# A change to a kernel

A Trainium2 kernel in raw Bass. Each change is traced through the code before it is run; then its result is given, and at the end why.

## The inputs

The reference program's inputs, by name, type and shape:

~~~text
x: float32 [12500, 16]
src: int32 [412500]
dst: int32 [412500]
edge_attr_16: float32 [412500, 16]
edge_attr_8: float32 [412500, 8]
node_vec1: float32 [12500, 1]
L0_gnn_W1: float32 [16, 256]
L0_gnn_b1: float32 [256]
L0_gnn_W2: float32 [256, 256]
L0_gnn_b2: float32 [256]
L0_gnn_root: float32 [16, 16]
L0_gnn_bias: float32 [16]
L0_gnn_gamma: float32 [16]
L0_gnn_beta: float32 [16]
L1_gnn_W_msg_tp: float32 [16, 8, 16]
L1_gnn_W_msg_lin: float32 [16, 16]
L1_gnn_W_upd_tp: float32 [16, 16, 16]
L1_gnn_W_upd_lin: float32 [16, 16]
~~~

## The kernel

This version passes the check below. Parts that the changes do not touch are left out, as marked.

~~~python
import math
from contextlib import ExitStack, contextmanager
import numpy as np
import concourse.bass as bass
from concourse import mybir
P = 128
D = 16
T = 8
GE = P * T
W = 2
WIDE = 4
ACT_TILES = 3
RING = 4
AHEAD = 3
TP = T - WIDE
TABLES = TP + 1
HR = P // D
HI = 2 * HR
# ... lines 19 to 21 left out
i32, i16 = mybir.dt.int32, mybir.dt.int16
# ... lines 23 to 25 left out
def need(engine, sem, count):
    if isinstance(count, int) and count <= 0:
        return
    engine.wait_ge(sem, count)
def each(engine, count, body, head=2, tail=0):
    for c in range(head):
        body(c, c % 2, c // 2)
    assert (count - head - tail) % 2 == 0
    with engine.Fori(0, (count - head - tail) // 2) as i:
        for u in range(head, head + 2):
            body(i * 2 + u, u % 2, i + u // 2)
    for c in range(count - tail, count):
        body(c, c % 2, c // 2)
def each_ring(engine, count, body, ring=4):
    for c in range(ring):
        body(c, c, 0)
    assert count % ring == 0
    with engine.Fori(0, (count - 2 * ring) // ring) as i:
        for u in range(ring):
            body(i * ring + (ring + u), u, i + 1)
    for u in range(ring):
        c = count - ring + u
        body(c, u, c // ring)
# ... lines 49 to 71 left out
        self.G = 2 * math.ceil((self.FULL + 1) / 2)
# ... lines 73 to 87 left out
def build(nc, x, src, dst, ea16, ea8, W1, b1, W2, b2, root, bias, gamma, beta,
          Wmsg, Wmsg_lin, Wupd, Wupd_lin, out):
    S = Shapes(x.shape[0], src.shape[0])
    with ExitStack() as ctx:
        def sb(name, shape, dt, c=ctx):
            return c.enter_context(nc.sbuf_tensor(name, shape, dt))
# ... lines 94 to 99 left out
        k.sums = [nc.dram_tensor(f"sums{t}", (S.N + P, D), f32, kind="Internal").ap()
# ... lines 101 to 108 left out
        k.trash = sb("trash", [P, 1], f32)
        k.weight = sb("weight", [P, 1], f32)
        k.weight25 = sb("weight25", [P, 1], f32)
        k.iota = sb("iota", [P, W * P], bf16)
# ... lines 113 to 118 left out
        k.bias = sb("biasb", [P, D], f32)
# ... lines 120 to 136 left out
        with semaphores(nc) as sem:
            setup(nc, S, k, sem, src, dst, x, W1, b1, W2, b2, root, bias, gamma, beta)
# ... lines 139 to 151 left out
def setup(nc, S, k, sem, src, dst, x, W1, b1, W2, b2, root, bias, gamma, beta):
    G, chunks = S.G, S.chunks
    CH = len(chunks)
    with ExitStack() as c:
        def sb(name, shape, dt):
            return c.enter_context(nc.sbuf_tensor(name, shape, dt))
        def ps(name):
            return c.enter_context(nc.psum_tensor(name, [P, 4, P], f32))
# ... lines 160 to 175 left out
        ps_s = [ps(f"ps_s{i}") for i in range(2)]
        tab_in = [[sem(f"tab_in{w}{i}") for i in range(CH)] for w in "ds"]
        rows_out = sem("rows_out")
# ... lines 179 to 197 left out
        def _(sp):
# ... lines 199 to 206 left out
            for i, (g0, n) in enumerate(chunks):
                sp.wait_ge(s_perm, i + 1)
                sp.dma_start(k.src_rows[g0:g0 + n, :],
                             perm[1][i][:, :, :].rearrange("g t p -> g (t p)")).then_inc(rows_out, 16)
                sp.wait_ge(d_perm, i + 1)
                sp.dma_start(k.dst_rows[g0:g0 + n, :],
                             perm[0][i][:, :, :].rearrange("g t p -> g (t p)")).then_inc(rows_out, 16)
            sp.wait_ge(stored, 32)
            sp.wait_ge(rows_out, 32 * CH)
        @block.gpsimd
        def _(pool):
# ... lines 218 to 229 left out
            pool.iota(iota_i[:, :], pattern=[[1, W * P]], base=0, channel_multiplier=0).then_inc(cst, 1)
            pool.iota(pidx_i[:, :], pattern=[[0, 1]], base=0, channel_multiplier=1).then_inc(cst, 1)
# ... lines 232 to 236 left out
            for i, (g0, n) in enumerate(chunks):
                pool.wait_ge(s_flt, i + 1)
                permute(1, i, s_perm)
                if i == CH - 1:
                    pool.wait_ge(reduced, CH)
                    last = flt[0][i]
# ... lines 243 to 250 left out
        def _(v):
# ... lines 252 to 266 left out
            def dst_out(i):
                g0, n = chunks[i]
                v.wait_ge(tr_d, i + 1)
                for h in range(2):
                    last = v.tensor_copy(k.dst[:, g0:g0 + n, 4 * h:4 * h + 4],
                                         ps_d[h][:, :, 0:n].rearrange("p t g -> p g t"))
                last.then_inc(ev_d, 1)
# ... lines 274 to 292 left out
            def body(ch, s, use):
                v.wait_ge(lin.done, ch + 1)
                y = lin.bank(s, 0)[:, :].rearrange("p (b w) -> p b w", w=2 * D)
                v.tensor_copy(rows[:, bass.ds(ch * T, T), D:2 * D], y[:, :, 0:D])
                v.tensor_tensor(k.agg[:, bass.ds(ch * T, T), :], y[:, :, D:2 * D],
                                k.bias[:, :].unsqueeze(1).broadcast_to([P, T, D]), ALU.add
                                ).then_inc(lin.taken, 1)
            each(v, S.NC, body, head=2 + S.NC % 2)
# ... lines 301 to 331 left out
        def _(a):
# ... lines 333 to 342 left out
            for i in range(CH):
                a.wait_ge(tab_in[1][i], landed(i))
                a.activation(flt[1][i][:, :], raw[1][i][:, :], ACT.Copy).then_inc(s_flt, 1)
            a.wait_ge(nodes.packed, nodes.ALL)
            a.activation(k.W2[:, :, :].rearrange("p j (o i) -> p j o i", i=D),
                         k.W2_io[:, :, :].rearrange("p j (i o) -> p j o i", o=D), ACT.Copy)
            norm.scalar(a)
            lin.scalar(a)
            for i, (g0, n) in enumerate(chunks):
                a.wait_ge(tr_s, i + 1)
                for h in range(2):
                    last = a.activation(k.src[:, g0:g0 + n, 4 * h:4 * h + 4],
                                        ps_s[h][:, :, 0:n].rearrange("p t g -> p g t"), ACT.Copy)
                last.then_inc(ev_s, 1)
        @block.tensor
        def _(pe):
# ... lines 359 to 362 left out
            for i, (g0, n) in enumerate(chunks):
                pe.wait_ge(s_flt, i + 1)
                need(pe, ev_s, i)
                for t in range(T):
                    last = pe.transpose(ps_s[t // 4][:, t % 4, 0:n], flt[1][i][:, t::T], k.ident[0:n, 0:n])
                last.then_inc(tr_s, 1)
# ... lines 369 to 372 left out
                for t in range(T):
                    last = pe.transpose(ps_d[t // 4][:, t % 4, 0:n], flt[0][i][:, t::T], k.ident[0:n, 0:n])
                last.then_inc(tr_d, 1)
            pe.wait_ge(ev_s, CH)
            for i, (g0, n) in enumerate(chunks):
                pe.wait_ge(diag_ready, i + 1)
                need(pe, vals_out, i - 1)
                pe.matmul(ps_s[i % 2][:, :, 0:n], k.ones[0:n, :], diag[i % 2][0:n, :, 0:n],
                          start=True, stop=True).then_inc(spread, 1)
class NodesIn:
    def __init__(self, nc, S, k, sem, c):
        def sb(name, shape, dt):
            return c.enter_context(nc.sbuf_tensor(name, shape, dt))
# ... lines 386 to 400 left out
    def load_weights(self, sp, b1, W2, b2, root, bias, gamma, beta):
# ... lines 402 to 411 left out
        for t, w in ((k.bias, bias), (k.gamma, gamma), (k.beta, beta)):
# ... lines 413 to 426 left out
def clear_tables(engine, S, k, zeroed):
    n = S.N * D // 125
    per = [(s, min(512, n - s)) for s in range(0, n, 512)]
    for t in range(TP):
        flat = k.sums[t][0:S.N, :].rearrange("a b -> (a b)").rearrange("(p f) -> p f", p=125)
        for s, m in per:
            engine.dma_start(flat[:, s:s + m], k.zeros[0:125, 0:m]).then_inc(zeroed, 16)
        engine.dma_start(k.sums[t][S.N:, :], k.zeros[:, 0:D]).then_inc(zeroed, 16)
    engine.wait_ge(zeroed, 16 * TP * (len(per) + 1))
class Norm:
    def __init__(self, nc, S, sem, c, name):
        def sb(n, shape):
            return c.enter_context(nc.sbuf_tensor(f"{name}_{n}", shape, f32))
# ... lines 440 to 443 left out
    def vector(self, v, link, x, h):
        def over(t):
            return t[:, :].unsqueeze(2).broadcast_to(self.shape)
        link(v.tensor_reduce(self.mean[:, :], x[:, :, :], X, ALU.add))
# ... lines 448 to 450 left out
        link(v.tensor_reduce(self.var[:, :], self.sq[:, :, :], X, ALU.add))
        v.tensor_scalar(self.var[:, :], self.var[:, :], 1.0 / D, LN_EPS,
                        ALU.mult, ALU.add).then_inc(self.var_ready, 1)
# ... lines 454 to 460 left out
class NodeLinear:
# ... lines 462 to 493 left out
    def copy(self, a, c, s):
        a.wait_ge(self.turned, c + 1)
        need(a, self.done, (c - 1) * self.pieces)
        a.activation(self.xT[s][:, :], self.ps_t[s][:, :], ACT.Copy).then_inc(self.copied, 1)
    def scalar(self, a):
        each(a, self.S.NC, lambda c, s, use: self.copy(a, c, s), head=2 + self.S.NC % 2)
# ... lines 500 to 506 left out
def set_windows(v, link, k, last, step):
    link(v.tensor_scalar_min(k.win[:, :], k.base[:, :], float(last)))
    v.tensor_copy(k.win_i[:, :], k.win[0:1, :])
    link(v.tensor_scalar_add(k.base[:, :], k.base[:, :], float(step)))
def layer0(nc, S, k, sem, c, ea16, n_passes):
    G = S.G
    def sb(name, shape, dt):
        return c.enter_context(nc.sbuf_tensor(name, shape, dt))
    def ps(name, shape, dt=f32):
        return c.enter_context(nc.psum_tensor(name, shape, dt))
# ... lines 517 to 521 left out
    idx = [sb(f"idx{r}", [P, T], i32) for r in range(RING)]
    xg = [sb(f"xg{r}", [P, T, 2 * D], f32) for r in range(RING)]
# ... lines 524 to 529 left out
    ps_e = ps("ps_e", [96, GE], bf16)
    ps_h = [ps(f"ps_h{j}", [P, 512]) for j in range(2)]
    ps_w = [ps(f"ps_w{u}", [P, 2, D, D]) for u in range(4)]
    ps_a = ps("ps_a", [P, W, 3, D])
    names = ("l0_dve ea_used e_hi e_res e_mid e_lo e_turned eT_ready hmm relued wmm multiplied "
             "reduced0 idx_ready msg_ready m_hi m_res m_mid m_lo hot_ready scattered ps_a_free added "
# ... lines 536 to 538 left out
    xg_in = [[sem(f"xg_in{r}{t}") for t in range(T)] for r in range(RING)]
    first_windows(nc, k, sem, c_ := ExitStack(), "l0", k.first)
    c_.close()
    with nc.Fori(0, n_passes) as _:
        with nc.Block() as block:
            @block.sync
            def _(sp):
                def load(g, s, use):
                    e0 = min(g * GE, S.E - GE) if isinstance(g, int) else sp.snap(g * GE)
                    need(sp, q["ea_used"], g - 1)
                    sp.dma_start(ea[s][:, :, :].rearrange("p t f -> p (t f)"),
                                 ea16[bass.ds(e0, GE), :].rearrange("(p t) f -> p (t f)", t=T)
                                 ).then_inc(ea_in[s], 16)
                each(sp, G, load, tail=2)
                clear_tables(sp, S, k, q["zeroed"])
            @block.gpsimd
            def _(pool):
                def gather(g, r, use):
                    pool.wait_ge(q["idx_ready"], g + 1)
                    need(pool, q["msg_ready"], g - RING + 1)
                    need(pool, q["wmm"], 4 * (g - 2) + 3)
                    pool.sem_inc(q["gathers_begun"], 1)
                    for t in range(T):
                        pool.indirect_dma_start(
                            xg[r][:, t, :], None, k.rows,
                            bass.IndirectOffsetOnAxis(ap=idx[r][:, t:t + 1], axis=0)
                        ).then_inc(xg_in[r][t], 16)
                each_ring(pool, G, gather, RING)
# ... lines 567 to 569 left out
            def _(a):
                def indices(g, r):
                    need(a, q["multiplied"], 4 * (g - RING + 1))
                    a.activation(idx[r][:, :], k.src[:, bass.ds(g, 1), :].rearrange("p g t -> p (g t)"),
                                 ACT.Copy).then_inc(q["idx_ready"], 1)
                def edges_hi(g, s, use):
                    a.wait_ge(ea_in[s], 16 * (use + 1))
                    need(a, q["e_turned"], g)
                    a.activation(ea_parts[:, :, 0:3, :],
                                 ea[s][:, :, :].unsqueeze(2).broadcast_to([P, T, 3, D]),
                                 ACT.Copy).then_inc(q["e_hi"], 1)
                def edges_mid(g):
                    a.wait_ge(q["e_res"], g + 1)
                    a.activation(ea_parts[:, :, 3:5, :],
                                 ea_res[:, :, :].unsqueeze(2).broadcast_to([P, T, 2, D]),
                                 ACT.Copy).then_inc(q["e_mid"], 1)
                def edges_T(g, s):
                    a.wait_ge(q["e_turned"], g + 1)
                    need(a, q["hmm"], 4 * (g - 1))
                    a.activation(eT[s][:, :], ps_e[:, :], ACT.Copy).then_inc(q["eT_ready"], 1)
                def relu(c, s):
                    need(a, q["wmm"], 2 * (c - 1))
                    for j in range(2):
                        a.wait_ge(q["hmm"], 2 * c + j + 1)
                        a.activation(hT[s][:, j, :], ps_h[j][:, :], ACT.Relu,
                                     bias=k.b1[:, j:j + 1]).then_inc(q["relued"], 1)
                def msg_hi(g, s):
                    a.wait_ge(q["msg_ready"], g + 1)
                    need(a, q["scattered"], g - 1)
                    a.activation(parts[s][:, :, 0, :], msg[s][:, :, :], ACT.Copy).then_inc(q["m_hi"], 1)
                def msg_mid(g, s):
                    a.wait_ge(q["m_res"], g + 1)
                    a.activation(parts[s][:, :, 1, :], msg_res[:, :, :], ACT.Copy).then_inc(q["m_mid"], 1)
# ... lines 603 to 614 left out
                def body(g, r, lap):
                    ahead = not isinstance(g, int)
                    s = r % 2
                    if ahead or g + 1 < G:
                        relu(g * 2 + 2, 0)
                        relu(g * 2 + 3, 1)
                    if ahead or g + 2 < G:
                        edges_T(g + 2, s)
                    if ahead or g + AHEAD < G:
                        indices(g + AHEAD, (r + AHEAD) % RING)
                    if ahead or g + 3 < G:
                        edges_hi(g + 3, 1 - s, lap * (RING // 2) + (r + 3) // 2)
                    msg_hi(g, s)
                    msg_mid(g, s)
                    if ahead or g + 3 < G:
                        edges_mid(g + 3)
                each_ring(a, G, body, RING)
            @block.tensor
            def _(pe):
                def turn(g):
                    pe.wait_ge(q["e_lo"], g + 1)
                    need(pe, q["eT_ready"], g)
                    for t in range(T):
                        last = pe.transpose(ps_e[:, t * P:(t + 1) * P],
                                            ea_parts[:, t, :, :].rearrange("p a f -> p (a f)"),
                                            k.identb[:, :])
                    last.then_inc(q["e_turned"], 1)
# ... lines 642 to 649 left out
                def edge_weights(c, half, units):
                    pe.wait_ge(q["relued"], 2 * c + 2)
                    for u in units:
                        need(pe, q["multiplied"], 2 * c + u - 3)
                        bank = ps_w[2 * half + u]
                        for w in range(2):
                            col = (2 * u + w) * P
                            for j in range(2):
                                last = pe.matmul(bank[:, w, :, :].rearrange("p i o -> p (i o)"),
                                                 hT[half][:, j, col:col + P], k.W2[:, j, :],
                                                 start=(j == 0), stop=(j == 1))
                        last.then_inc(q["wmm"], 1)
                def scatter(g, s):
                    pe.wait_ge(q["m_lo"], g + 1)
                    pe.wait_ge(q["hot_ready"], g + 1)
                    need(pe, q["ps_a_free"], g)
                    for t in range(T):
                        for b in range(W):
                            last = pe.matmul(ps_a[:, b, :, :].rearrange("p a o -> p (a o)"),
                                             hot[s][:, t, b * P:(b + 1) * P],
                                             parts[s][:, t, :, :].rearrange("p a o -> p (a o)"),
                                             start=(t == 0 and b == 0), stop=(t == T - 1),
                                             skip_group_check=True)
                    last.then_inc(q["scattered"], 1)
# ... lines 674 to 676 left out
                def body(g, s, use):
                    ahead = not isinstance(g, int)
                    hidden(g * 2 + 1, g, 1, s)
                    edge_weights(g * 2, 0, (0, 1))
                    if ahead or g + 1 < G:
                        hidden(g * 2 + 2, g + 1, 0, 1 - s)
                    edge_weights(g * 2 + 1, 1, (0, 1))
                    if ahead or g + 2 < G:
                        turn(g + 2)
                    if ahead or g >= 1:
                        scatter(g - 1, 1 - s)
                each(pe, G, body, head=4, tail=2)
                scatter(G - 1, 1)
            @block.vector
            def _(v):
                link = chain(v, q["l0_dve"])
                set_windows(v, link, k, S.B, W)
                link(v.scalar_tensor_tensor(k.rel[:, :, :],
                                            k.win[:, :].unsqueeze(2).broadcast_to([P, G, T]), float(-P),
                                            k.dst[:, :, :], ALU.mult, ALU.add))
# ... lines 697 to 707 left out
                def unit(g, r, u, lap):
                    n = g * 4 + u
                    v.wait_ge(q["wmm"], n + 1)
                    for t in (2 * u, 2 * u + 1):
                        v.wait_ge(xg_in[r][t], 16 * (lap + 1))
                    need(v, q["reduced0"], n - 1)
                    v.tensor_tensor(prod[u % 2][:, :, :, :], ps_w[u][:, :, :, :],
                                    xg[r][:, 2 * u:2 * u + 2, 0:D].unsqueeze(2).broadcast_to([P, 2, D, D]),
                                    ALU.mult).then_inc(q["multiplied"], 1)
                def sum_unit(g, s, u):
                    n = g * 4 + u
                    v.wait_ge(q["multiplied"], n + 1)
                    v.tensor_reduce(msg[s][:, 2 * u:2 * u + 2, :],
                                    prod[u % 2][:, :, :, :], X,
                                    ALU.add).then_inc(q["reduced0"], 1)
                def add_bias(g, s, r):
                    v.wait_ge(q["reduced0"], g * 4 + 4)
                    v.tensor_tensor(msg[s][:, :, :], msg[s][:, :, :], xg[r][:, :, D:2 * D],
                                    ALU.add).then_inc(q["msg_ready"], 1)
# ... lines 727 to 735 left out
                def one_hot(g, s, tiles):
                    if tiles[0] == 0:
                        need(v, q["scattered"], g - 1)
                    for t in tiles:
                        last = v.tensor_scalar(hot[s][:, t, :], k.iota[:, :],
                                               k.rel[:, bass.ds(g, 1), t:t + 1].rearrange("p g t -> p (g t)"),
                                               None, ALU.is_equal)
                    if tiles[-1] == T - 1:
                        last.then_inc(q["hot_ready"], 1)
                def add_window(g):
                    v.wait_ge(q["scattered"], g + 1)
                    need(v, q["added"], g)
                    v.tensor_reduce(win_sum[:, :, :], ps_a[:, :, :, :].rearrange("p w a o -> p w o a"), X,
                                    ALU.add).then_inc(q["ps_a_free"], 1)
                    at = v.value_load(k.win_i[0:1, bass.ds(g, 1)], min_val=0, max_val=S.B)
                    v.wait_ge(q["ps_a_free"], g + 1)
                    v.tensor_tensor(k.agg[:, bass.ds(at, W), :], k.agg[:, bass.ds(at, W), :],
                                    win_sum[:, :, :], ALU.add).then_inc(q["added"], 1)
# ... lines 754 to 759 left out
                def body(g, r, lap):
                    ahead = not isinstance(g, int)
                    s = r % 2
                    unit(g, r, 0, lap)
                    unit(g, r, 1, lap)
                    sum_unit(g, s, 0)
                    unit(g, r, 2, lap)
                    sum_unit(g, s, 1)
                    unit(g, r, 3, lap)
                    sum_unit(g, s, 2)
                    sum_unit(g, s, 3)
                    add_bias(g, s, r)
                    if ahead or g + 3 < G:
                        edges_res(g + 3, 1 - s)
                    one_hot(g, s, (0, 1, 2, 3))
                    msg_residue(g, s)
                    one_hot(g, s, (4, 5, 6, 7))
                    msg_lo(g, s)
                    if ahead or g + 3 < G:
                        edges_lo(g + 3)
                    if ahead or g >= 1:
                        add_window(g - 1)
                each_ring(v, G, body, RING)
                add_window(G - 1)
                v.wait_ge(q["added"], G)
        clear_all(nc, [*q.values(), *ea_in, *(x for r in xg_in for x in r)])
def between(nc, S, k, sem, c, Wmsg, Wmsg_lin, Wupd_lin):
    def sb(name, shape, dt=f32):
        return c.enter_context(nc.sbuf_tensor(name, shape, dt))
# ... lines 789 to 791 left out
    t0, sums, mean, var = sb("bn_t0", [P, S.BP, D]), sb("bn_s", [P, D]), sb("bn_m", [P, D]), sb("bn_v", [P, D])
# ... lines 793 to 823 left out
    def _(v):
        link = chain(v, n["bt_dve"])
        valid = k.valid[:, :].unsqueeze(2).broadcast_to([P, S.BP, D])
        def over(t):
            return t[:, :].unsqueeze(1).broadcast_to([P, S.BP, D])
        agg = k.agg[:, :, :]
        link(v.tensor_tensor(t0[:, :, :], agg, valid, ALU.mult))
        v.tensor_reduce(sums[:, :], t0[:, :, :].rearrange("p b f -> p f b"), X, ALU.add).then_inc(n["bn_part"], 1)
# ... lines 832 to 836 left out
        v.tensor_reduce(sums[:, :], t0[:, :, :].rearrange("p b f -> p f b"), X, ALU.add).then_inc(n["bn_part"], 1)
        v.wait_ge(n["bn_sum"], 2)
        v.tensor_scalar(var[:, :], ps_m[:, 1, :], 1.0 / S.N, BN_EPS, ALU.mult, ALU.add).then_inc(n["bn_var"], 1)
# ... lines 840 to 843 left out
        link(v.tensor_tensor(agg, agg, over(k.beta), ALU.add))
        link(v.tensor_scalar_max(agg, agg, 0.0))
        link(v.tensor_tensor(k.x[:, :, :], k.x[:, :, :], agg, ALU.add))
        norm.vector(v, link, k.x, k.h)
        v.sem_inc(n["h1_ready"], 1)
        link(v.tensor_tensor(k.x[:, :, :], k.x[:, :, :], k.h[:, :, :], ALU.add))
        def body(c_, s, use):
            for j in range(2):
                piece, b0 = c_ * 2 + j, c_ * T + 4 * j
                v.wait_ge(n["q_hi"], piece + 1)
                need(v, n["q_lo"], piece - 1)
                y = lin.bank(s, j)[:, :].rearrange("p (b w) -> p b w", w=P)
                v.tensor_tensor(res[j][:, :, :], y, k.Q[:, bass.ds(b0, 4), 0, :],
                                ALU.subtract).then_inc(lin.taken, 1)
            for j in range(2):
                piece, b0 = c_ * 2 + j, c_ * T + 4 * j
                v.wait_ge(n["q_mid"], piece + 1)
                v.tensor_tensor(k.Q[:, bass.ds(b0, 4), 2, :], res[j][:, :, :],
                                k.Q[:, bass.ds(b0, 4), 1, :], ALU.subtract).then_inc(n["q_lo"], 1)
        each(v, S.NC, body, head=2 + S.NC % 2)
    @block.scalar
    def _(a):
        a.wait_ge(n["bd_in"], 16 * T)
        a.activation(bd_msg[:, :, :].rearrange("p b (h j) -> p b h j", j=J),
                     bd_jh[:, :, :].rearrange("p b (j h) -> p b h j", j=J),
                     ACT.Copy).then_inc(n["bd_turned"], 1)
# ... lines 870 to 872 left out
        def parts(c_, s, use):
            if not isinstance(c_, int) or c_ + 1 < S.NC:
                lin.copy(a, c_ + 1, 1 - s)
            for j in range(2):
# ... lines 877 to 879 left out
                a.activation(k.Q[:, bass.ds(b0, 4), 0, :], y, ACT.Copy).then_inc(n["q_hi"], 1)
            for j in range(2):
                piece, b0 = c_ * 2 + j, c_ * T + 4 * j
                a.wait_ge(lin.taken, piece + 1)
                a.activation(k.Q[:, bass.ds(b0, 4), 1, :], res[j][:, :, :], ACT.Copy).then_inc(n["q_mid"], 1)
        lin.copy(a, 0, 0)
        each(a, S.NC, parts, head=3 - S.NC % 2, tail=1)
    @block.tensor
    def _(pe):
        for r in range(2):
            pe.wait_ge(n["bn_part"], r + 1)
            pe.matmul(ps_m[:, r, :], k.ones[:, :], sums[:, :], start=True, stop=True).then_inc(n["bn_sum"], 1)
# ... lines 892 to 894 left out
def layer1(nc, S, k, sem, c, ea8, n_passes):
    G, J = S.G, ea8.shape[1]
    NORM = float(1.0 / np.float32(np.sqrt(D * J)))
    def sb(name, shape, dt):
        return c.enter_context(nc.sbuf_tensor(name, shape, dt))
    def ps(name, shape, dt=f32):
        return c.enter_context(nc.psum_tensor(name, shape, dt))
    ea = [sb(f"e8_{s}", [P, T, J], f32) for s in range(2)]
    dst_row = [sb(f"dst_row{s}", [P, GE], i16) for s in range(2)]
    src_row = [sb(f"src_row{s}", [P, TP, P], i16) for s in range(2)]
    hotT = [sb(f"hotT{s}", [P, GE], bf16) for s in range(2)]
    same = [sb(f"same{s}", [P, TP, P], bf16) for s in range(2)]
    q_win = [sb(f"q_win{s}", [P, 3 * P], bf16) for s in range(2)]
    node_id = sb("node_id", [P, G], f32)
    prod = [sb(f"prod1_{s}", [P, 4, D, J], f32) for s in range(2)]
    pre = [sb(f"pre{s}", [P, T, D], f32) for s in range(2)]
    msg = [sb(f"msg1_{s}", [P, T, D], f32) for s in range(2)]
    msg_res = sb("msg1_res", [P, TP, D], f32)
    NP = 3 * D + 1
    parts = [sb(f"parts1_{s}", [P, TP, 3 * (D + 1)], bf16) for s in range(2)]
    halves = [sb(f"halves{s}", [P, WIDE, D, 2], f32r) for s in range(2)]
    def part_of(s, a):
        return parts[s][:, :, :].rearrange("p t (f a) -> p t f a", a=3)[:, :, 0:D, a]
    total = [sb(f"total{s}", [P, TP, D], f32) for s in range(2)]
    gap = sb("gap", [P, G, TP], f32)
# ... lines 920 to 926 stand in the diff
    minus_col = sb("minus_col", [P, G, WIDE], f32)
    square = sb("square", [P, ACT_TILES, 2 * S.LC], bf16)
    src_r = sb("src_r", [P, G, WIDE], f32)
    hot_col = [sb(f"hot_col{s}", [P, WIDE, 2, S.LC], f32r) for s in range(2)]
    placed = [sb(f"placed{s}", [P, WIDE, HI, D, 2], f32r) for s in range(2)]
    acc = sb("acc_wide", [P, 4, S.LC], f32)
    ps_wide = ps("ps_wide", [P, 4, 512])
# ... lines 934 to 936 left out
    names = ("l1_dve l1_tables hotT_ready same_ready gathered mult1 red1 silu_ready n_hi n_res n_mid n_lo "
             "summed total_ready rowf_ready row_ready scatters_begun "
# ... lines 939 to 942 left out
    added = [sem(f"sum_added{t}") for t in range(TP)]
# ... lines 944 to 946 left out
    with nc.Block() as block:
        @block.gpsimd
        def _(pool):
            pool.iota(iota_col[:, :], pattern=[[1, 2 * S.LC]], base=0, channel_multiplier=0).then_inc(iota_set, 1)
            pool.wait_ge(iota_set, 1)
        @block.vector
        def _(v):
            link = chain(v, tables_dve)
            v.memset(acc[:, :, :], 0.0)
            v.tensor_scalar(gap[:, :, :], k.src[:, :, 0:TP], k.trash[:, 0:1], None, ALU.subtract)
            link(v.tensor_copy(src_i[:, :, :], k.src[:, :, TP:]))
            link(v.tensor_scalar(src_i[:, :, :], src_i[:, :, :], int(math.log2(HI)), None,
# ... lines 959 to 961 left out
            link(v.scalar_tensor_tensor(src_r[:, :, :], src_col[:, :, :], float(-HI), k.src[:, :, TP:],
                                        ALU.mult, ALU.add))
            for s in range(2):
                v.tensor_copy(parts[s][:, :, 3 * D:NP], k.weight[:, :].unsqueeze(1).broadcast_to([P, TP, 1])
                              ).then_inc(weights_set, 1)
            v.wait_ge(weights_set, 2)
    with nc.Fori(0, n_passes) as _:
        with nc.Block() as block:
            @block.sync
            def _(sp):
                sp.wait_ge(q["l1_tables"], 1)
                def load(g, s, use):
                    e0 = min(g * GE, S.E - GE) if isinstance(g, int) else g * GE
# ... lines 975 to 978 left out
                    at = sp.value_load(k.win_i[0:1, bass.ds(g, 1)], min_val=0, max_val=P * (S.BP - 1))
                    sp.dma_start(q_win[s][:, :], k.q_rows[bass.ds(at, P), :]
                                 ).then_inc(in_sems["win_in"][s], 16)
                    sp.dma_start(ea[s][:, :, :].rearrange("p t f -> p (t f)"),
                                 ea8[bass.ds(e0, GE), :].rearrange("(p t) f -> p (t f)", t=T)
                                 ).then_inc(in_sems["e8_in"][s], 16)
                    sp.dma_start(dst_row[s][:, :],
                                 k.dst_rows[bass.ds(g, 1), :].broadcast_to([P, GE])
                                 ).then_inc(in_sems["drow_in"][s], 16)
                    sp.dma_start(src_row[s][:, 0:TP, :].rearrange("p t f -> p (t f)"),
                                 k.src_rows[bass.ds(g, 1), 0:TP * P].broadcast_to([P, TP * P])
# ... lines 990 to 999 left out
                def body(g, s, use):
                    load(g, s, use)
                    if isinstance(g, int) and g == 1:
                        by_node(k.h_rows, k.h)
                    if isinstance(g, int) and g == 2:
                        by_node(k.x_rows, k.x)
                    if isinstance(g, int) and g == 3:
                        sp.wait_ge(q["by_node_out"], 64)
                        in_runs(k.hp, k.h_rows)
                        in_runs(k.xp, k.x_rows)
                each(sp, G, body, head=4, tail=2)
                table = k.sums[TP][0:HI * S.LO, :].rearrange("(c r) f -> c (r f)", r=HI)
# ... lines 1012 to 1014 left out
                             turned[:, 0:full, :, :].rearrange("p i r f -> p i (r f)")
                             ).then_inc(q["wt_stored"], 16)
                sp.dma_start(table[full * P:, :],
                             turned[0:n, i, :, :].rearrange("p r f -> p (r f)")).then_inc(q["wt_stored"], 16)
                sp.wait_ge(q["runs_in"], 64)
                sp.wait_ge(q["wt_stored"], 32)
            @block.vector
# ... lines 1022 to 1027 stand in the diff
                    v.wait_ge(in_sems["drow_in"][s], 16 * (use + 1))
                    need(v, q["gathered"], (g - 1) * 2)
                    v.tensor_scalar(hotT[s][:, :], dst_row[s][:, :], node_id[:, bass.ds(g, 1)], None,
                                    ALU.is_equal).then_inc(q["hotT_ready"], 1)
                def same_source(g, s, use):
                    v.wait_ge(in_sems["srow_in"][s], 16 * (use + 1))
                    need(v, q["summed"], g - 1)
                    for t in range(TP):
                        last = v.tensor_scalar(same[s][:, t, :], src_row[s][:, t, :],
                                               k.src[:, bass.ds(g, 1), t:t + 1].rearrange("p g t -> p (g t)"),
                                               None, ALU.is_equal)
                    last.then_inc(q["same_ready"], 1)
                def unit(g, s, u, use):
                    n = g * 2 + u
                    if u == 0:
                        v.wait_ge(in_sems["e8_in"][s], 16 * (use + 1))
                    v.wait_ge(q["gathered"], n + 1)
                    need(v, q["red1"], n - 1)
                    v.tensor_tensor(prod[u][:, :, :, :], ps_q[u][:, :, :, :],
                                    ea[s][:, 4 * u:4 * u + 4, :].unsqueeze(2).broadcast_to([P, 4, D, J]),
                                    ALU.mult).then_inc(q["mult1"], 1)
                def sum_unit(g, s, u):
# ... lines 1050 to 1053 left out
                    v.tensor_reduce(pre[s][:, 4 * u:4 * u + 4, :],
                                    prod[u][:, :, :, :], X,
                                    ALU.add).then_inc(q["red1"], 1)
                def residue(g, s):
                    v.wait_ge(q["n_hi"], g + 1)
                    need(v, q["n_lo"], g)
                    v.tensor_tensor(msg_res[:, :, :], msg[s][:, 0:TP, :], part_of(s, 0),
                                    ALU.subtract).then_inc(q["n_res"], 1)
                def half_low(g, s):
                    v.wait_ge(q["half_hi"], g + 1)
                    need(v, q["place_ready"], g - 1)
                    v.tensor_tensor(halves[s][:, :, :, 1], msg[s][:, TP:, :],
# ... lines 1066 to 1070 left out
                def columns(g, s):
                    need(v, q["wide_done"], g - 1)
                    for w in range(WIDE - ACT_TILES):
                        last = v.tensor_scalar(
                            hot_col[s][:, w, :, :].rearrange("p a b -> p (a b)"),
                            iota_col[:, :], src_col[:, bass.ds(g, 1), w], None, ALU.is_equal)
                    last.then_inc(q["col_ready"], 1)
                def place(g, s):
                    need(v, q["wide_done"], g - 1)
                    v.wait_ge(q["half_lo"], g + 1)
# ... lines 1081 to 1087 stand in the diff
                    last.then_inc(q["place_ready"], 1)
# ... lines 1089 to 1095 stand in the diff
                same_source(0, 0, 0)
                def body(g, s, use):
                    ahead = not isinstance(g, int)
                    unit(g, s, 0, use)
                    if ahead or g >= 1:
                        residue(g - 1, 1 - s)
                    sum_unit(g, s, 0)
                    if ahead or g + 1 < G:
                        one_hot(g + 1, 1 - s, use if s == 0 else use + 1)
                    unit(g, s, 1, use)
                    if ahead or g >= 1:
                        low(g - 1, 1 - s)
                        half_low(g - 1, 1 - s)
                    sum_unit(g, s, 1)
                    if ahead or g >= 2:
                        rows_to(g - 2, s)
                    if ahead or g >= 1:
                        place(g - 1, 1 - s)
                    if ahead or g >= 1:
                        columns(g - 1, 1 - s)
                    if ahead or g + 1 < G:
                        same_source(g + 1, 1 - s, use if s == 0 else use + 1)
                each(v, G, body, head=4, tail=2)
                residue(G - 1, 1)
                low(G - 1, 1)
                half_low(G - 1, 1)
                place(G - 1, 1)
                columns(G - 1, 1)
                rows_to(G - 2, 0)
                rows_to(G - 1, 1)
                v.wait_ge(q["wide_done"], G)
                v.tensor_tensor(acc[:, :, :], acc[:, :, :], ps_wide[:, :, 0:S.LC],
                                ALU.add).then_inc(q["acc_added"], 1)
                v.wait_ge(q["acc_added"], 1)
            @block.scalar
            def _(a):
# ... lines 1132 to 1137 left out
                def hi(g, s):
                    a.wait_ge(q["silu_ready"], g + 1)
                    need(a, q["summed"], g - 1)
                    a.activation(part_of(s, 0), msg[s][:, 0:TP, :], ACT.Copy).then_inc(q["n_hi"], 1)
                def half_high(g, s):
                    a.wait_ge(q["silu_ready"], g + 1)
                    need(a, q["place_ready"], g - 1)
                    a.activation(halves[s][:, :, :, 0], msg[s][:, TP:, :], ACT.Copy).then_inc(q["half_hi"], 1)
                def mid(g, s):
                    a.wait_ge(q["n_res"], g + 1)
                    a.activation(part_of(s, 1), msg_res[:, :, :], ACT.Copy).then_inc(q["n_mid"], 1)
                def total_out(g, s):
# ... lines 1150 to 1156 stand in the diff
                                 ).then_inc(q["row_ready"], 1)
                def squares(g):
                    need(a, q["wide_done"], g - 1)
                    need(a, q["col_ready_act"], g)
                    for n in range(ACT_TILES):
                        last = a.activation(square[:, n, :], iota_col[:, :], ACT.Square,
                                            bias=minus_col[:, bass.ds(g, 1), WIDE - ACT_TILES + n])
                    last.then_inc(q["squared"], 1)
                def columns(g, s):
                    a.wait_ge(q["squared"], g + 1)
                    a.activation(hot_col[s][:, WIDE - ACT_TILES:, :, :].rearrange("p w a b -> p (w a b)"),
                                 square[:, :, :].rearrange("p w b -> p (w b)"), ACT.Relu,
                                 bias=k.ones[:, 0:1], scale=-1.0).then_inc(q["col_ready_act"], 1)
                def body(g, s, use):
                    silu(g, s)
                    hi(g, s)
                    half_high(g, s)
                    squares(g)
                    mid(g, s)
                    if not isinstance(g, int) or g >= 2:
                        total_out(g - 2, s)
                        rows_out(g - 2, s)
                    columns(g, s)
                each(a, G, body, head=4)
                total_out(G - 2, 0)
                rows_out(G - 2, 0)
                total_out(G - 1, 1)
                rows_out(G - 1, 1)
                for m, (i, n, r) in enumerate(pieces):
                    a.wait_ge(q["wt_done"], m + 1)
                    a.activation(turned[0:n, i, r, :], ps_wide[0:n, m % 4, 0:P], ACT.Copy
                                 ).then_inc(q["wt_copied"], 1)
            @block.tensor
            def _(pe):
                pe.wait_ge(q["l1_tables"], 1)
                def gather(g, s, use):
                    pe.wait_ge(q["hotT_ready"], g + 1)
                    pe.wait_ge(in_sems["win_in"][s], 16 * (use + 1))
                    for u in range(2):
                        need(pe, q["mult1"], g * 2 + u - 1)
                        for w in range(4):
                            t = 4 * u + w
                            for part in range(3):
                                last = pe.matmul(ps_q[u][:, w, :, :].rearrange("p h j -> p (h j)"),
                                                 hotT[s][:, t * P:(t + 1) * P],
                                                 q_win[s][:, part * P:(part + 1) * P],
                                                 start=(part == 0), stop=(part == 2))
                        last.then_inc(q["gathered"], 1)
# ... lines 1205 to 1215 stand in the diff
                def sum_wide(g, s):
                    pe.wait_ge(q["place_ready"], g + 1)
                    pe.wait_ge(q["col_ready"], g + 1)
                    pe.wait_ge(q["col_ready_act"], g + 1)
                    for w in range(WIDE):
                        for part in range(2):
                            for r in range(2):
                                for a in range(2):
                                    last = pe.matmul(
# ... lines 1225 to 1227 left out
                                        start=isinstance(g, int) and g == 0 and w == 0 and part == 0,
                                        stop=isinstance(g, int) and g == G - 1 and w == WIDE - 1 and part == 1,
                                        skip_group_check=True)
                    last.then_inc(q["wide_done"], 1)
                def body(g, s, use):
                    gather(g, s, use)
                    if not isinstance(g, int) or g >= 2:
                        sum_wide(g - 2, s)
                    if not isinstance(g, int) or g >= 1:
                        sum_rows(g - 1, 1 - s)
                each(pe, G, body, head=4)
                sum_rows(G - 1, 1)
                sum_wide(G - 2, 0)
                sum_wide(G - 1, 1)
                pe.wait_ge(q["acc_added"], 1)
                for m, (i, n, r) in enumerate(pieces):
                    flat = acc[:, 2 * r:2 * r + 2, :].rearrange("p a b -> p (a b)")
                    need(pe, q["wt_copied"], m - 3)
                    pe.transpose(ps_wide[0:n, m % 4, 0:P], flat[:, i * P:i * P + n], k.ident[:, :]
                                 ).then_inc(q["wt_done"], 1)
            @block.gpsimd
            def _(pool):
                def scatter(g, s, use):
                    pool.wait_ge(q["row_ready"], g + 1)
                    pool.wait_ge(q["total_ready"], g + 1)
                    for t in range(TP):
                        need(pool, added[t], 16 * g)
                        pool.sem_inc(q["scatters_begun"], 1)
                        pool.indirect_dma_start(
                            k.sums[t], bass.IndirectOffsetOnAxis(ap=row[s][:, t:t + 1], axis=0),
                            total[s][:, t, :], None, compute_op=ALU.add).then_inc(added[t], 16)
                each(pool, G, scatter)
                for t in range(TP):
                    pool.wait_ge(added[t], 16 * G)
                pool.dma_reset()
        clear_all(nc, [*q.values(), *(x for r in in_sems.values() for x in r), *added])
def finish(nc, S, k, sem, c, Wupd, out):
    FP, FC = S.FP, S.FC
    NF = math.ceil(FC / T)
    MID = T * (NF // 2)
    SPLIT = ((0, MID), (MID, FC))
    NLIN = float(1.0 / np.float32(np.sqrt(D)))
    NUPD = float(1.0 / np.float32(np.sqrt(D * D)))
    def sb(name, shape):
        return c.enter_context(nc.sbuf_tensor(name, shape, f32))
    def ps(name, shape):
        return c.enter_context(nc.psum_tensor(name, shape, f32))
# ... lines 1275 to 1283 left out
    ps_t = [ps(f"ps_t{i}", [P, FP]) for i in range(2)]
    ps_l, ps_o = ps("ps_lin", [FP, T, D]), ps("ps_out", [FP, T, D])
    ps_u = [ps(f"ps_upd{i}", [FP, 2, D, D]) for i in range(4)]
# ... lines 1287 to 1308 left out
    def _(sp):
        for h, (c0, c1) in enumerate(SPLIT):
            for t in range(TABLES):
                runs = k.sums[t][0:S.N, :].rearrange("(p c) f -> p c f", p=FP)
# ... lines 1313 to 1321 left out
    def add_tables(engine, h):
        c0, c1 = SPLIT[h]
        engine.wait_ge(tab_in[h][0], 32)
        for t in range(1, TABLES):
            engine.wait_ge(tab_in[h][t], 32)
            need(engine, summed[h], t - 1)
            engine.tensor_tensor(acc[:, c0:c1, :], acc[:, c0:c1, :], part[t - 1][:, c0:c1, :],
                                 ALU.add).then_inc(summed[h], 1)
# ... lines 1330 to 1386 left out
    def _(a):
# ... lines 1388 to 1391 left out
        def copy(kind, ch):
# ... lines 1393 to 1401 left out
            a.activation(to[0:m, :], ps_t[n % 2][0:m, :], ACT.Copy).then_inc(copied, 1)
        def linear_out(ch):
            a.wait_ge(lin_done, ch + 1)
            a.activation(agg[:, at(ch), :], ps_l[:, 0:nodes(ch), :], ACT.Copy, scale=NLIN
# ... lines 1406 to 1410 left out
        a.activation(bd_upd[:, :, :].rearrange("p b (k h) -> p b k h", h=D),
                     bd_hk[:, :, :].rearrange("p b (h k) -> p b k h", k=D), ACT.Copy).then_inc(bd_ready, 1)
# ... lines 1413 to 1426 left out
    def _(v):
        add_tables(v, 0)
        def product(ch, j):
# ... lines 1430 to 1433 left out
            v.tensor_tensor(prod[n % 2][:, :, :, :], ps_u[n % 4][:, :, :, :],
                            agg[:, b0:b0 + 2, :].unsqueeze(2).broadcast_to([FP, 2, D, D]),
                            ALU.mult).then_inc(upd_taken, 1)
        def reduce(ch, j):
            n, b0 = first_pair[ch] + j, T * ch + 2 * j
            v.wait_ge(upd_taken, n + 1)
            v.tensor_reduce(u[:, b0:b0 + 2, :], prod[n % 2][:, :, :, :], X, ALU.add).then_inc(reduced, 1)
        def result(ch):
            v.wait_ge(out_done, ch + 1)
            xs = k.xp[:, at(ch), :]
            v.scalar_tensor_tensor(xs, ps_o[:, 0:nodes(ch), :], NLIN, xs, ALU.mult, ALU.add
# ... lines 1445 to 1473 left out
~~~

## The check

Each version is built for the chip and then run in the instruction-level simulator with its race detector on. The run must end, and the outputs must be finite and agree with the reference within bounds. A version can fail by a data race, a semaphore race, a deadlock, NaN or inf, wrong values, a read of memory that it has not written, or a refusal by the build. The simulator fills memory that was never written with NaN and refuses most reads of bytes that still belong to an earlier tile.

## Change 1, to the kernel above

~~~diff
--- before.py
+++ after.py
@@ -920,7 +920,8 @@
     row_f = [sb(f"row_f{s}", [P, TP], f32) for s in range(2)]
     row = [sb(f"row{s}", [P, TP], i32) for s in range(2)]
     ps_q = [ps(f"ps_q1{u}", [P, 4, D, J]) for u in range(2)]
-    ps_s = [ps(f"ps_s1{s}", [P, T, 64]) for s in range(2)]
+    ps_s = ps("ps_sums", [P, T, 64])
+    ps_r = ps("ps_r", [P, HI, 2 * D])
     iota_col = sb("iota_col", [P, 2 * S.LC], i16)
     src_i = sb("src_int", [P, G, WIDE], i32)
     src_col = sb("src_col", [P, G, WIDE], f32)
@@ -1022,6 +1023,7 @@
             def _(v):
                 link = chain(v, q["l1_dve"])
                 set_windows(v, link, k, P * (S.BP - 1), P)
+                v.tensor_copy(ps_r[:, :, :], k.iota[:, 0:HI].unsqueeze(2).broadcast_to([P, HI, 2 * D]))
                 link(v.tensor_scalar(node_id[:, :], k.win[:, :], k.pidx[:, 0:1], None, ALU.add))
                 v.sem_inc(q["l1_tables"], 1)
                 def one_hot(g, s, use):
@@ -1081,7 +1083,7 @@
                     for w in range(WIDE):
                         last = v.scalar_tensor_tensor(
                             placed[s][:, w, :, :, :].rearrange("p r f a -> p r (f a)"),
-                            k.iota[:, 0:HI].unsqueeze(2).broadcast_to([P, HI, 2 * D]),
+                            ps_r[:, :, :],
                             src_r[:, bass.ds(g, 1), w],
                             halves[s][:, w, :, :].bitcast(f32).rearrange("p f a -> p (f a)").unsqueeze(1)
                             .broadcast_to([P, HI, 2 * D]), ALU.is_equal, ALU.mult)
@@ -1089,7 +1091,7 @@
                 def rows_to(g, s):
                     v.wait_ge(q["summed"], g + 1)
                     need(v, q["row_ready"], g - 1)
-                    v.scalar_tensor_tensor(row_f[s][:, 0:TP], ps_s[s][:, 0:TP, D], k.weight25[:, 0:1],
+                    v.scalar_tensor_tensor(row_f[s][:, 0:TP], ps_s[:, 0:TP, D], k.weight25[:, 0:1],
                                            gap[:, bass.ds(g, 1), 0:TP].rearrange("p g t -> p (g t)"),
                                            ALU.is_lt, ALU.mult).then_inc(q["rowf_ready"], 1)
                 one_hot(0, 0, 0)
@@ -1150,7 +1152,7 @@
                     a.wait_ge(q["rowf_ready"], g + 1)
                     for t in range(TP):
                         need(a, added[t], 16 * (g - 1))
-                    a.activation(total[s][:, 0:TP, :], ps_s[s][:, 0:TP, 0:D], ACT.Copy
+                    a.activation(total[s][:, 0:TP, :], ps_s[:, 0:TP, 0:D], ACT.Copy
                                  ).then_inc(q["total_ready"], 1)
                 def rows_out(g, s):
                     a.activation(row[s][:, 0:TP], row_f[s][:, 0:TP], ACT.Identity, bias=k.trash[:, 0:1]
@@ -1205,11 +1207,11 @@
                 def sum_rows(g, s):
                     pe.wait_ge(q["n_lo"], g + 1)
                     pe.wait_ge(q["same_ready"], g + 1)
-                    need(pe, q["total_ready"], g - 1)
+                    need(pe, q["total_ready"], g)
                     for t in range(TP):
                         for part in range(3):
                             n = D + 1 if part == 0 else D
-                            last = pe.matmul(ps_s[s][:, t, 0:n], same[s][:, t, :],
+                            last = pe.matmul(ps_s[:, t, 0:n], same[s][:, t, :],
                                              parts[s][:, t, :].rearrange("p (f a) -> p f a", a=3)[:, 0:n, part],
                                              start=(part == 0), stop=(part == 2), skip_group_check=True)
                     last.then_inc(q["summed"], 1)
~~~

### Trace

1. The diff, hunk by hunk.
 - Allocation: two tensors `ps_s1{s}` become one `ps_sums` [P, T, 64]. `ps_r` [P, HI, 2D] is new in PSUM.
 - Vector prologue, per pass: a `tensor_copy` from broadcast `k.iota[:, 0:HI]` into `ps_r`.
 - `place`: in0 becomes `ps_r` instead of broadcast bf16 `k.iota`.
 - `rows_to`: reads `ps_s[:, 0:TP, D]` without a slot.
 - `total_out`: reads `ps_s[:, 0:TP, 0:D]` without a slot.
 - `sum_rows`: writes the single bank, and its wait becomes `need(pe, q["total_ready"], g)` where it was g - 1.

2. PSUM space. `(h j)` fills 128 columns with D = 16, so J = 8.
 - `ps_q` is 4·16·8 = 512 fp32, one bank, twice.
 - `ps_sums` is 8·64 = 512 fp32, one bank.
 - HR = 8 and HI = 16, so `ps_r` is 16·32 = 512 fp32, one bank.
 - `ps_wide` is four banks.

 The total is 2 + 1 + 1 + 4 = 8, the same as the old 2 + 2 + 4. The change adds no bank.

3. Legality of the `ps_r` operands. The copy writes fp32 into PSUM from VectorE. The Trainium skill's PSUM page allows 4-byte writes there and at most one PSUM tensor input per VectorE instruction. In `place`, in0 is `ps_r`, in1 is `halves` in SBUF, and the scalar `src_r` is an SBUF pointer, so there is one PSUM tensor input. The values 0..15 are exact in bf16 and fp32, so the `is_equal` result is unchanged. This operand is legal.

4. Is `ps_r` visible before the first `place`? The copy carries no increment. The next instruction on VectorE is `link(v.tensor_scalar(node_id...))`, and a later `place(0)` follows many VectorE instructions plus `v.wait_ge(q["half_lo"], g + 1)`, whose increment comes from a later instruction of the same strictly FIFO engine. The body of `chain` is not printed, but the `half_lo` wait alone puts a completion after the copy. No other engine touches that bank. On a second pass the copy rewrites the same values in a new block after the previous pass. That suspicion closes.

5. Can PE overwrite `ps_sums` while it is read? `sum_rows(g)` needs `total_ready` ≥ g, so `total_out(0..g-1)` have finished. `total_out(g-1)` began with `a.wait_ge(q["rowf_ready"], g)`, so `rows_to(g-1)` had finished reading column D. Both readers of trip g-1 precede the writes of trip g. In the other direction, `rows_to(g)` waits for `summed` ≥ g + 1, and `total_out(g)` waits for `rowf_ready` ≥ g + 1, which follows it. The bank has one user at a time. On data ordering the tighter wait does its job.

6. The tighter wait has a cost: can it always be met? The queue orders that matter are:
 - PE body(g): `gather(g)`, `sum_wide(g - 2)`, `sum_rows(g - 1)`.
 - Scalar body(g): `silu(g)`, `hi(g)`, `half_high(g)`, `squares(g)`, `mid(g)`, then `total_out(g - 2)`, `rows_out(g - 2)`, `columns(g)`.
 - Vector body(g): `unit(g, 0)`, `residue(g - 1)`, ..., `unit(g, 1)`, ..., `rows_to(g - 2)`, `place(g - 1)`, ....

 All these engines take their instructions in program order, and waits block what stands behind them.

7. First trips. PE body(0) runs `gather(0)`, raising `gathered` to 2. Body(1) runs `gather(1)` (to 4) and `sum_rows(0)`, where `need(..., 0)` returns at once. `sum_rows(0)` waits for `n_lo` ≥ 1, which comes from `low(0)` in Vector body(1), behind `unit(1, 1)` and so behind `gather(1)` only. It also depends on `n_mid` through Scalar `mid(0)`, which waits for `n_res` ≥ 1 from `residue(0)` in Vector body(1), after `unit(1, 0)`. `gather(1)` is already issued, so this resolves. `summed` becomes 1.

8. Trip g = 2 on PE. `gather(2)` raises `gathered` to 6. `sum_wide(0)` needs `place(0)` and `columns(0)`, which stand in Vector body(1) and Scalar body(0), with no dependence on a later gather. Then `sum_rows(1)` meets `need(pe, q["total_ready"], 1)`. Only `total_out(0)` raises `total_ready` to 1, and it stands in Scalar body(2).

9. Scalar body(2) ahead of `total_out(0)`. `hi(2)` needs `summed` ≥ 1, met. `half_high(2)` needs `place_ready` ≥ 1, met by `place(0)`. `squares(2)` needs `wide_done` ≥ 1, met by `sum_wide(0)`. `mid(2)` has `a.wait_ge(q["n_res"], g + 1)`, that is `n_res` ≥ 3, the increment of `residue(2)`.

10. Where does `residue(2)` stand? In Vector body(3), after `unit(3, 0)`. That unit has `v.wait_ge(q["gathered"], n + 1)` with n = 6, so `gathered` ≥ 7. Only `gather(3)` with u = 0 raises it to 7, and `gather(3)` opens PE body(3), behind the blocked `sum_rows(1)` of body(2). The circle is complete:
 - PE `sum_rows(1)` waits for Scalar `total_out(0)`.
 - Scalar `total_out(0)` stands behind `mid(2)`, which waits for Vector `residue(2)`.
 - Vector `residue(2)` stands behind `unit(3, 0)`, which waits for PE `gather(3)`.
 - PE `gather(3)` stands behind `sum_rows(1)`.

11. Does the old count resolve the same place? With `need(total_ready, g - 1)`, `sum_rows(1)` needed 0. `sum_rows(2)` in PE body(3) needed `total_out(0)`, and there `gather(3)` had already been issued, so `unit(3, 0)` and `residue(2)` could go. The old slack of one trip was exactly what broke the circle. The order of the bodies is unchanged, and heads of 4 make trips 0 to 3 plain integers, so the guard `g >= 2` does run `total_out(0)` in Scalar body(2) after `mid(2)`.

12. Middle and last trips never occur. For any g ≥ 2 the same circle holds with g - 1, g - 2, g and g + 1. No other printed line raises `total_ready`, `n_res` or `gathered`.

13. Weighing. `ps_r`, the bank count and the ordering on `ps_sums` close. The circle at trip 2 depends on no timing: three waits and fixed queue orders make it certain in the first pass of layer 1. No earlier fault is shown. The run is expected to stop with PE, Scalar and Vector each waiting for the next.

Verdict before the run: it deadlocks (chance of passing: 2 in 100).

### Result

The version deadlocked.

~~~text
DeadlockException: Deadlock detected!
simulate(): machine quiescent with 37 timeline(s) still parked — deadlock:
  core 0 I-4011: parked on SemWait { wait: SyncWait { sync_type: semaphore, id: 226, ant_name: Some("mult1"), wait_mode: sem_ge_reg, wait_value: None, wait_reg: Some("SP_tmp_4007") }, receive_overhead_ns: 0 }
  core 0 I-4191: parked on SemWait { wait: SyncWait { sync_type: semaphore, id: 233, ant_name: Some("summed"), wait_mode: sem_ge_imm, wait_value: Some(2), wait_reg: None }, receive_overhead_ns: 7 }
  core 0 I-4616: parked on SemWait { wait: SyncWait { sync_type: semaphore, id: 230, ant_name: Some("n_res"), wait_mode: sem_ge_imm, wait_value: Some(3), wait_reg: None }, receive_overhead_ns: 8 }
[cut]
~~~

## Trying a fix

Step 10 found this circle: `n_res` ≥ 3 is Scalar's `mid(2)`. `summed` ≥ 2 is Vector's nearer stop, `same_source(3)`, ahead of `unit(3, 0)`. `mult1` is SP's; the list is cut. `total_out(0)` must precede `mid(2)`, since one bank needs the tighter count.

~~~diff
--- before.py
+++ after.py
@@ -1175,8 +1175,8 @@
                     half_high(g, s)
                     squares(g)
-                    mid(g, s)
                     if not isinstance(g, int) or g >= 2:
                         total_out(g - 2, s)
                         rows_out(g - 2, s)
+                    mid(g, s)
                     columns(g, s)
                 each(a, G, body, head=4)
~~~

`total_out(g - 2)` now needs only `rows_to(g - 2)` of Vector body(g), which precedes `same_source(g + 1)` and needs `sum_rows(g - 2)` from the previous PE body. So `sum_rows(g - 1)` can run, then `residue(g)` and `mid(g)`. The tail resolves too: `mid(G - 1)` needs nothing from `sum_rows(G - 1)`. Counts and slots stay. The remaining risk is a wait in the left-out lines of `load`, or a fault in the `ps_r` operand. Chance of passing: 88 in 100.

The patched version passed the check.

The pass confirms that `total_out(g - 2)` ahead of `mid(g)` cures the deadlock; the patched version was not run on a chip. One bank and `ps_r` stay. It gives up `mid(g)` running ahead of `total_out(g - 2)`. "must precede" is too strong: `residue(g)` before `same_source(g + 1)` could also serve (not run). "needs only `rows_to(g - 2)`" is false: `total_out(g - 2)` also waits for `added[t]` ≥ 16 · (g - 3).

## Why change 1 failed

The deciding rule: a blocked wait holds everything that stands behind it in its engine's queue. In the passing kernel, `need(pe, q["total_ready"], g - 1)` with two banks let `sum_rows(1)` go at 0. With the tighter count it waits for `total_out(0)`, which stands behind `mid(2)`; `mid(2)` waits for `residue(2)`, which stands behind `same_source(3)`, and that waits for `sum_rows(1)`.

A chip would hang too: the Trainium skill's page on debugging hangs names unsatisfiable semaphore waits as a cause.

The trace in hindsight. The verdict was right, and steps 8 to 10 reached the cause. Step 12 claims too much: at g = G - 1 there is no `gather(G)` or `unit(G, 0)`, and `residue(G - 1)` stands after the Vector loop, so the circle holds only up to g = G - 2; the run never gets there, so the verdict is untouched. Step 10 is incomplete: the prerequisites through `unit(3, 0)` and `gather(3)` are real, but Vector stops earlier, at the end of body(2), which step 6's list hid under "....". Step 9 also skips `squares(2)`'s `col_ready_act` ≥ 2, met by `columns(1)`. The waits inside `silu` and `low` stand on left-out lines, so step 7's use of `n_mid` cannot be checked on the printed code. The patched version passed with `ps_r`, the single bank and the tighter count in place, which agrees with steps 2 to 5.

To carry over. When a wait is tightened by a trip, as when two buffers become one, place every increment it now needs in its engine's body order and follow all the waits ahead of it, including those at the end of the previous trip, until each is met or leads back to the tightened wait.
